# A change to a kernel

A Trainium2 kernel in raw Bass for eight cores. Each change is traced through the code before it is run; then its result is given, and at the end why.

## The inputs

From the reference program:

~~~python
kernel_name = 'mk_seq_postln_d1_jaxref_1024_fc5a3f'
def setup_inputs(seed: int = 0):
    np.random.seed(seed)
    _w = jnp.asarray
    def _L0_attn_setup():
        import jax, jax.numpy as jnp
        import numpy as np
        NUM_HEADS = 16
        key = jax.random.key(seed)
        ks = jax.random.split(key, 9)
        B, L, D = (8, 1024, 1024)
        H, dk, dv = (NUM_HEADS, 64, 64)
        s = 0.02
        return {'x': jax.random.normal(ks[0], (B, L, D), dtype=jnp.float32), 'Wq': jax.random.normal(ks[1], (D, H * dk), dtype=jnp.float32) * s, 'bq': jax.random.normal(ks[2], (H * dk,), dtype=jnp.float32) * s, 'Wk': jax.random.normal(ks[3], (D, H * dk), dtype=jnp.float32) * s, 'bk': jax.random.normal(ks[4], (H * dk,), dtype=jnp.float32) * s, 'Wv': jax.random.normal(ks[5], (D, H * dv), dtype=jnp.float32) * s, 'bv': jax.random.normal(ks[6], (H * dv,), dtype=jnp.float32) * s, 'Wo': jax.random.normal(ks[7], (H * dv, D), dtype=jnp.float32) * s, 'bo': jax.random.normal(ks[8], (D,), dtype=jnp.float32) * s}
    _L0_attn_in = _L0_attn_setup()
    def _L0_ffn_setup():
        import jax, jax.numpy as jnp
        import numpy as np
        EPS = 1e-05
        def _quantize(W):
            gamma = jnp.mean(jnp.abs(W))
            return jnp.clip(jnp.round(W / (gamma + EPS)), -1.0, 1.0)
        key = jax.random.key(seed)
        k_x, k_w1, k_b1, k_w2, k_b2 = jax.random.split(key, 5)
        n_embd = 1024
        d_ff = 4 * n_embd
        B, S = (4, 4096)
        bound1 = 1.0 / np.sqrt(n_embd)
        bound2 = 1.0 / np.sqrt(d_ff)
        x = jax.random.normal(k_x, (B, S, n_embd), dtype=jnp.float32)
        W1 = jax.random.uniform(k_w1, (d_ff, n_embd), jnp.float32, -bound1, bound1)
        b1 = jax.random.uniform(k_b1, (d_ff,), jnp.float32, -bound1, bound1)
        W2 = jax.random.uniform(k_w2, (n_embd, d_ff), jnp.float32, -bound2, bound2)
        b2 = jax.random.uniform(k_b2, (n_embd,), jnp.float32, -bound2, bound2)
        return {'x': x, 'W1': W1, 'b1': b1, 'W2': W2, 'b2': b2}
    _L0_ffn_in = _L0_ffn_setup()
    _d = {
        "L0_attn_x": _L0_attn_in["x"],
        "L0_attn_Wq": _L0_attn_in["Wq"],
        "L0_attn_bq": _L0_attn_in["bq"],
        "L0_attn_Wk": _L0_attn_in["Wk"],
        "L0_attn_bk": _L0_attn_in["bk"],
        "L0_attn_Wv": _L0_attn_in["Wv"],
        "L0_attn_bv": _L0_attn_in["bv"],
        "L0_attn_Wo": _L0_attn_in["Wo"],
        "L0_attn_bo": _L0_attn_in["bo"],
        "L0_ffn_W1": _L0_ffn_in["W1"],
        "L0_ffn_b1": _L0_ffn_in["b1"],
        "L0_ffn_W2": _L0_ffn_in["W2"],
        "L0_ffn_b2": _L0_ffn_in["b2"],
    }
    _x0 = _d["L0_attn_x"]
    _d["L0_attn_x"] = jax.random.normal(jax.random.fold_in(jax.random.key(seed), 1), (2, 8192, 1024), dtype=_x0.dtype)
    del _x0
    return _d
~~~

## The kernel

This version passes the check below. Parts that the changes do not touch are left out, as marked.

~~~python
import numpy as np
import concourse.bass as bass
import concourse.mybir as mybir
from concourse.bass_utils import run_bass_kernel_spmd
from contextlib import ExitStack
F32 = mybir.dt.float32
BF16 = mybir.dt.bfloat16
AF = mybir.ActivationFunctionType
ALU = mybir.AluOpType
AX = mybir.AxisListType
AP = bass.AP
NB = 4
NP = 8
STEPS = 64
HSTEPS = NP * STEPS
TOTAL = NB * HSTEPS
DRAIN = 3
PTR = 10
QR = 3
WR = 6
CR = 4
OR = 4
O_AT = 28
SOFT_SCALE = float(2.0 ** -10)
LN_EPS = 1e-5
QN = 4096 * 1024
RECS = 8
X_LAG = 30
NORM_LAG = 3
EARLY = 3
LN_GAP = 13
RATE = 3.22
EXP_SLOTS = 4.2
PAUSE = 8
def slots_of(group):
    return {"f2": 64, "s": 1}.get(group[0], 16)
def ffn_groups(h, first=0):
    return ([("o", h, t) for t in range(first, 4)] + [("f1", h, i) for i in range(16)]
            + [("f2", h, i) for i in range(4)])
PRO = ([("k", 0, m) for m in range(4)] + [("q", 0, 0)] + [("v", 0, f) for f in range(4)])
WSUM = {("v", 1, 3): ("s", 0, 0), ("q", 2, 1): ("s", 0, 1)}
ATT = ([("q", 0, m) for m in range(1, 4)] + [("k", h, m) for h in range(1, 4) for m in range(4)]
       + [("v", h, f) for h in range(1, 4) for f in range(4)]
       + [("q", h, m) for h in range(1, 4) for m in range(4)]
       + [g for h in range(3) for g in ffn_groups(h)] + [("o", NB - 1, t) for t in range(EARLY)])
ATT = [x for g in ATT for x in ([g, WSUM[g]] if g in WSUM else [g])]
E1 = 8
TAIL = ([("e1", NB - 1, i) for i in range(E1 // 2)] + [("o", NB - 1, 3)]
        + [("e1", NB - 1, i) for i in range(E1 // 2, E1)] + [("f1", NB - 1, i) for i in range(E1, 16)]
        + [("g1", NB - 1, i) for i in range(E1)] + [("f2", NB - 1, i) for i in range(4)])
HIDDEN = {"e1": (0, 384), "f1": (0, 512), "g1": (384, 512)}
GROUPS = PRO + ATT + TAIL
GIDX = {g: i for i, g in enumerate(GROUPS)}
NPRO, NATT = len(PRO), len(PRO) + len(ATT)
UNITS = [(p, g, (b + i) % 2, odd) for p in range(NB * NP) for b in range(16) for i in range(2)
         for g in (2 * b, 2 * b + 1) for odd in range(2)]
def value_count(p, g):
    return 64 * p + 4 * (g // 2) + 3 + g % 2
def is_switch(group, k):
    return k % 8 == 4 if group[0] == "f2" else k == 8
def plan():
    due, after = [0.0] * len(UNITS), TOTAL + 2.0
    for u in reversed(range(len(UNITS))):
        p, g, _, _ = UNITS[u]
        due[u] = min(STEPS * p + 2 * g + PTR - 2 + 0.67, after)
        after = due[u] - (2.3 if u % 128 == 0 else 0.34)
    rows, at, sums = [], {}, {}
    clock, last_exp, exp_before = 0.0, 0.0, 0.0
    u, value_free = 0, 0.0
    G, k, filler_free, filler_step = NPRO, 0, 0.0, 1
    credit = 0.0
    for s in range(TOTAL + DRAIN):
        row, kind = [], ""
        if s < TOTAL:
            clock = max(clock, exp_before + 0.5) + 1
            exp_before, last_exp = last_exp, max(last_exp, clock + 1.2) + EXP_SLOTS
            credit = min(credit + RATE, 4.5)
        else:
            credit = 99.0
        while credit >= 1:
            value = (u < len(UNITS) and s >= STEPS * UNITS[u][0] + 2 * UNITS[u][1] + 3 and clock >= value_free
                     and not (kind == "value" and u % 8 == 4))
            fill = s < TOTAL and G < NATT and s >= filler_step and clock >= filler_free
            if fill:
                switch = is_switch(GROUPS[G], k)
                if kind == "fill" and switch:
                    fill = False
                if k == slots_of(GROUPS[G]) - 1 and (clock < value_free or u % 128 > 120):
                    fill = False
            if value and (not fill or due[u] <= s + len(row) / 3):
                row.append(UNITS[u])
                kind = "value"
                u += 1
                if u % 128 == 0:
                    value_free = clock + 1 + PAUSE
                    sums[u // 128 - 1] = s
            elif fill:
                row.append(G)
                kind = "fill"
                at.setdefault(G, []).append(s)
                k += 1
                if k == slots_of(GROUPS[G]):
                    G, k, filler_free = G + 1, 0, clock + 1 + PAUSE
                    name, h, i = GROUPS[G]
                    if name == "o":
                        filler_step = HSTEPS * h + STEPS * (2 * i + 2) + O_AT
                        if h > 0:
                            filler_step = max(filler_step, at[GIDX["f2", h - 1, i // 2 * 2 + 1]][-1] + X_LAG)
# ... lines 109 to 117 left out
SLOTS, FILL_AT, SUMS_AT = plan()
ENDS = {FILL_AT[G][-1]: G for G in range(NPRO, NATT)}
SUMS_TAKEN = {s: p for p, s in SUMS_AT.items()}
NORM_OF = {next((t for t in range(s + NORM_LAG, s + NORM_LAG + 3) if t in SUMS_TAKEN), s + NORM_LAG): G
           for s, G in ENDS.items()}
def bank(G):
    if G < NPRO:
        return G % 3, G - 3
    if G < NATT:
        return 0, (G - 1 if G > NPRO else 6)
    i = G - NATT
    return i % 3, (G - 3 if i >= 3 else G - 1 if i == 0 else -1)
BY_ACT = {G for G in range(NATT, len(GROUPS)) if GROUPS[G][0] in HIDDEN}
TAKEN = {G: 2 * sum(1 for k in range(G) if (k in BY_ACT) == (G in BY_ACT)) for G in range(len(GROUPS))}
def side_plan():
    ends, taken = set(ENDS), set(SUMS_AT.values())
    norm, prep = {}, {}
    def is_free(s, long):
        near = (s - 1, s, s + 1, s + 2) if long else (s - 1, s, s + 1)
        return not (s in norm or any(n in ends or n in taken for n in near))
# ... lines 138 to 141 left out
                s += 1
            norm[s] = (p, k)
            s += 1
    s = 6
    for i in range(128):
        while not is_free(s, i >= 64) or i >= 64 and s + 1 in norm:
            s += 1
# ... lines 149 to 151 left out
NORM, PREP = side_plan()
NORMED = {p: s for s, (p, k) in NORM.items() if k == RECS + 1}
assert all(NORMED[NP * h + 2 * t + 1] < FILL_AT[GIDX["o", h, t]][0] for _, h, t in ATT if _ == "o")
QUANT_AT = {i - 64: s for s, i in PREP.items() if i >= 64}
SUMMED = {i // 32: s for s, i in PREP.items() if i in (31, 63)}
assert all(SUMMED[w] + 4 < FILL_AT[GIDX["s", 0, w]][0] < QUANT_AT[32 * w] for w in range(2))
CHUNKS = [c for G, (kind, h, i) in enumerate(GROUPS)
          for c in ([(G, i, True)] if kind in HIDDEN else
                    [(G, 16 + (i % 2) * 8 + k, k == 7) for k in range(8)] if kind == "f2" else [])]
CHUNK = {}
for number, (G, _, _) in enumerate(CHUNKS):
    CHUNK.setdefault(G, number)
CHUNK_INC = [sum(1 for _, _, last in CHUNKS[:c + 1] if not last) for c in range(len(CHUNKS))]
def chunk_use(c, last):
    at, i = FILL_AT[CHUNKS[c][0]], CHUNKS[c][1]
    return at[15 * last] if i < 16 else at[i % 8 * 8 + 7 * last]
assert all(QUANT_AT[2 * c + 1] + 10 < chunk_use(c, 0) for c in range(32))
STAGED = [g for g in PRO + ATT if g[0] == "q" or (g[0] in "kv" and g[1] >= 1)]
SIDX = {g: i for i, g in enumerate(STAGED)}
def staged_count(n, ring):
    return sum(32 if STAGED[k][0] == "q" else 16 for k in range(n + 1) if k % ring == n % ring)
SR = 3
KV_AT = 26
def build_nc():
    nc = bass.Bass("TRN2", target_bir_lowering=False)
    def dram(name, shape, dtype=F32, kind="ExternalInput"):
        return nc.dram_tensor(name, shape, dtype, kind=kind)
    xh = dram("x", [2048, 1024])
    xth = dram("xT", [NB, 128, 4096])
    wh = {k: dram(n, [128, 8192]) for k, n in (("q", "Wq"), ("k", "Wk"), ("v", "Wv"))}
# ... lines 182 to 192 left out
    def alloc(name, shape, dtype):
        at = off[0]
        nbytes = shape[-1] * (2 if dtype == BF16 else 4)
        off[0] = at + ((nbytes + 31) // 32) * 32
        assert off[0] <= 229344, f"sbuf overflow at {name}: {off[0]}"
        return nc.alloc_sbuf_tensor_at(name, shape, dtype, offset=at)
    K = alloc("K", [128, 4096], BF16)
    V = alloc("V", [128, 8192], BF16)
    Q = alloc("Q", [128, QR * 1024], BF16)
    PT = alloc("PT", [128, PTR * 1024], BF16)
# ... lines 203 to 226 left out
    W = {"k": alloc("Wk_sb", [128, 8192], BF16), "v": alloc("Wv_sb", [128, 8192], BF16)}
    C0 = off[0]
    W["q"] = alloc("Wq_sb", [128, 8192], BF16)
    xT = [alloc(f"xT{i}", [128, 4096], BF16) for i in range(3)]
    bk_bc = alloc("bk_bc", [128, 1024], F32)
    bq_bc = alloc("bq_bc", [128, 1024], F32)
    off[0] = A0
    Wo = alloc("Wo_sb", [128, 8192], BF16)
# ... lines 235 to 240 left out
    with ExitStack() as es:
        E = es.enter_context
        psS = E(nc.psum_tensor("psS", [128, 2048], F32))
        psO = E(nc.psum_tensor("psO", [128, 1024], F32))
        psF = E(nc.psum_tensor("psF", [128, 1024], F32))
        def sem(name):
            return E(nc.semaphore(name))
        sW = {k: sem(f"sW{k}") for k in "kqvo"}
        sXT = [sem(f"sXT{i}") for i in range(3)]
        sBias, sBias2 = sem("sBias"), sem("sBias2")
        sStg = [sem(f"sStg{i}") for i in range(SR)]
        sQ = [sem(f"sQ{i}") for i in range(QR)]
# ... lines 253 to 260 left out
        pS, pV, pF, pW, pX = sem("pS"), sem("pV"), sem("pF"), sem("pW"), sem("pX")
        pT = sem("pT")
        aExp, aEv = sem("aExp"), sem("aEv")
        vInit, vEv, vO, vRec, vMul = sem("vInit"), sem("vEv"), sem("vO"), sem("vRec"), sem("vMul")
# ... lines 265 to 267 left out
        blk = E(nc.Block())
        def out_banks(G):
            i = bank(G)[0]
            if i == 0:
                return psF[:, 0:512], psF[:, 512:1024]
            at = (i - 1) * 1024
            return psS[:, at:at + 512], psS[:, at + 512:at + 1024]
        @blk.gpsimd
        def _(e):
            def load_xt(h):
                e.dma_start(xT[h % 3][:, :], AP(xth, h * 524288, [[4096, 128], [1, 4096]])
                            ).then_inc(sXT[h % 3], 16)
            def load_w(k):
                e.dma_start(W[k][:, :], wh[k].ap()[:, :]).then_inc(sW[k], 16)
            e.memset(mhalf[:, :], -0.5).then_inc(gInit, 1)
            load_xt(0)
            load_w("k")
            load_w("q")
            load_w("v")
            load_xt(1)
            load_xt(2)
            def load_x1(h, t):
                if h > 0:
                    e.wait_ge(sY[t], 16 * h)
                e.dma_start(x1[:, t * 1024:t * 1024 + 1024],
                            AP(xh, (h * 512 + t * 128) * 1024, [[1024, 128], [1, 1024]])).then_inc(sX1[t], 16)
            def add_bo(h, t):
                e.wait_ge(sX1[t], 16 * (h + 1))
                e.tensor_tensor(x1[:, t * 1024:t * 1024 + 1024], x1[:, t * 1024:t * 1024 + 1024],
                                bo_bc[:, :], ALU.add).then_inc(gBo, 1)
            def add_b2(h, t):
                e.wait_ge(vLn1, 4 * h + t + 1)
                e.tensor_tensor(x1[:, t * 1024:t * 1024 + 1024], x1[:, t * 1024:t * 1024 + 1024],
                                b2_bc[:, :], ALU.add).then_inc(gB2, 1)
            def inverse_std(t, n):
                inverse[0] += 1
                e.wait_ge(vMv, inverse[0])
                if inverse[0] > 1:
                    e.wait_ge(gRstd, inverse[0] - 1)
                e.tensor_scalar(vareps[:, 0:n], AP(mv, 2 * t + 1, [[8, 128], [2, n]]), LN_EPS, None, ALU.add
                                ).then_inc(gVar, 1)
                e.wait_ge(gVar, inverse[0])
                e.tensor_tensor(rstd[:, t:t + n], vareps[:, 0:n], mhalf[:, 0:n], ALU.pow).then_inc(gRstd, 1)
# ... lines 311 to 313 left out
            for s in range(TOTAL):
# ... lines 315 to 318 left out
                if s in ENDS:
                    kind, h, i = GROUPS[ENDS[s]]
                    if (kind, h, i) == ("q", 0, 3):
                        e.wait_ge(pF, ENDS[s] + 1)
                        load_xt(3)
                    if kind == "v" and 4 * (h - 1) + i < 8:
                        m = 4 * (h - 1) + i
                        if m == 0:
                            e.wait_ge(pF, GIDX["k", 3, 3] + 1)
                        e.dma_start(Wo[:, m * 1024:m * 1024 + 1024],
                                    AP(woh, m * 131072, [[1024, 128], [1, 1024]])).then_inc(sW["o"], 16)
                    if kind == "q" and h == 1:
                        load_x1(0, i)
# ... lines 332 to 350 left out
        def _(e):
            e.dma_start(bk_bc[:, :], AP(bkh, 0, [[0, 128], [1, 1024]])).then_inc(sBias, 16)
            e.dma_start(bq_bc[:, :], AP(bqh, 0, [[0, 128], [1, 1024]])).then_inc(sBias, 16)
            e.dma_start(bvc[:, :], bvh.ap()[:, :]).then_inc(sBias, 16)
            e.dma_start(b1c[:, :], b1h.ap()[:, :]).then_inc(sBias, 16)
            def store_stage(G):
                kind, h, m = GROUPS[G]
                e.wait_ge(vEv, 2 * G + 2)
                n = SIDX[kind, h, m]
                at = (n % SR) * 1024
                if kind == "v":
                    e.dma_start(AP(vsh, (8 * h + 2 * m) * 65536, [[512, 128], [65536, 2], [1, 512]]),
                                stg[:, at:at + 1024]).then_inc(sStg[n % SR], 16)
                    return
                if kind == "k":
                    e.dma_start(AP(ksh, (4 * h + m) * 131072, [[1024, 128], [1, 1024]]),
                                stg[:, at:at + 1024]).then_inc(sStg[n % SR], 16)
                    return
                for par in range(2):
                    e.dma_start(AP(qsh, (8 * h + 2 * m + par) * 65536, [[1024, 64], [1, 1024]]),
                                stg[64 * par:64 * par + 64, at:at + 1024]).then_inc(sStg[n % SR], 16)
            def load_q(p):
                h, j = p // NP, p % NP
                n = SIDX["q", h, j // 2]
                e.wait_ge(sStg[n % SR], staged_count(n, SR))
                if p >= QR:
                    e.wait_ge(pS, STEPS * (p - QR + 1))
                for par in range(2):
                    e.dma_start(Q[64 * par:64 * par + 64, (p % QR) * 1024:(p % QR) * 1024 + 1024],
                                AP(qsh, (8 * h + j) * 65536, [[1024, 64], [1, 1024]])).then_inc(sQ[p % QR], 16)
# ... lines 381 to 394 left out
            def load_chunk(c):
# ... lines 396 to 401 left out
                else:
                    e.wait_ge(pF, GIDX["q", 3, 3] + 1)
                i = CHUNKS[c][1]
                if i < 16:
# ... lines 406 to 410 left out
            def prep_load(i):
                if i >= CR:
                    e.wait_ge(vPrep, i - CR + 1)
                src = w1h if i % 64 < 32 else w2h
                e.dma_start(Wch[:, (i % CR) * 1024:(i % CR) * 1024 + 1024],
                            AP(src, (i % 32) * 131072, [[1024, 128], [1, 1024]])
                            ).then_inc(sWch[i % CR], 16)
            def prep_store(i):
                e.wait_ge(vPrep, i + 1)
                dst = wq1h if i % 64 < 32 else wq2h
                e.dma_start(AP(dst, (i % 32) * 131072, [[1024, 128], [1, 1024]]),
                            qout[:, (i % OR) * 1024:(i % OR) * 1024 + 1024]).then_inc(sQw[i % OR], 16)
            def transpose_x1(h, t):
                e.wait_ge(vX1bf, 4 * h + t + 1)
                e.dma_start_transpose(AP(x1T, t * 128, [[4096, 128], [512, 8], [1, 128]]),
                                      x1bf[t % 2][:, :]).then_inc(sX1T[t % 2], 16)
            def store_y(h, t):
                e.wait_ge(vY, 4 * h + t + 1)
                e.dma_start(AP(yh, (h * 512 + t * 128) * 1024, [[1024, 128], [1, 1024]]),
                            x1[:, t * 1024:t * 1024 + 1024]).then_inc(sY[t], 16)
            store_stage(GIDX["q", 0, 0])
            load_q(0)
            load_q(1)
            e.wait_ge(pS, 1)
            e.dma_start(bo_bc[:, :], AP(boh, 0, [[0, 128], [1, 1024]])).then_inc(sBias2, 16)
            e.dma_start(b2_bc[:, :], AP(b2h, 0, [[0, 128], [1, 1024]])).then_inc(sBias2, 16)
            for i in range(CR):
                prep_load(i)
            chunk = 0
            for s in range(TOTAL):
                if s in ENDS:
                    G = ENDS[s]
# ... lines 443 to 482 left out
            for t in (2, 3):
                for half in range(2):
                    e.wait_ge(vY, 4 * NB - 1 + (t - 2) * 2 + half)
                    e.dma_start(AP(yh, ((NB - 1) * 512 + t * 128) * 1024 + half * 512, [[1024, 128], [1, 512]]),
                                x1[:, t * 1024 + half * 512:t * 1024 + half * 512 + 512]).then_inc(sY[t], 16)
            for t in range(4):
                e.wait_ge(sY[t], 16 * NB + (16 if t >= 2 else 0))
        @blk.tensor
        def _(e):
            def group_wait(G, second):
                prev = bank(G)[1]
                if prev >= 0:
                    e.wait_ge(aEv if prev in BY_ACT else vEv, TAKEN[prev] + 1 + second)
            def proj_operands(G, tile, kc, lo, hi):
                kind, h, i = GROUPS[G]
                w, x = W[kind], xT[h % 3]
                if kind == "v":
                    at = kc * 1024 + (2 * i + tile) * 128
                    return w[lo:hi, at:at + 128], x[lo:hi, kc * 512:kc * 512 + 512]
                at = kc * 1024 + tile * 512
                return x[lo:hi, kc * 512 + i * 128:kc * 512 + i * 128 + 128], w[lo:hi, at:at + 512]
            def out_operands(G, tile, m, lo, hi):
                t, at = GROUPS[G][2], m * 1024 + tile * 512
                return A2[lo:hi, m * 512 + t * 128:m * 512 + t * 128 + 128], Wo[lo:hi, at:at + 512]
            def ffn1_operands(G, tile, kc, lo, hi):
                first, end = HIDDEN[GROUPS[G][0]]
                at = tile * 1024 + kc * 128
                return (ring[CHUNK[G] % WR][lo:hi, at:at + 128],
                        x1T[lo:hi, kc * 512 + first:kc * 512 + end])
            def ffn2_operands(G, tile, oc, lo, hi):
                _, h, i = GROUPS[G]
                c = CHUNK[G] + oc // 4
                at = oc * 512 + (i // 2 * 2 + tile) * 128
                return hT[lo:hi, at:at + 128], ring[c % WR][lo:hi, (oc % 4) * 512:(oc % 4) * 512 + 512]
            def sum_operands(G, tile, kc, lo, hi):
                w = GROUPS[G][2]
                return ones[lo:hi, :], gacc[lo:hi, w:w + 1]
            OPERANDS = {"s": sum_operands, "k": proj_operands, "q": proj_operands, "v": proj_operands, "o": out_operands,
                        "e1": ffn1_operands, "f1": ffn1_operands, "g1": ffn1_operands, "f2": ffn2_operands}
            def group_inputs(G):
                kind, h, i = GROUPS[G]
                if kind in "kqv" and (i == 0 or G == NPRO):
                    e.wait_ge(sXT[h % 3], 16 * (h // 3 + 1))
                    e.wait_ge(sW[kind], 16)
                if kind == "s":
                    e.wait_ge(vGacc, i + 1)
                if kind == "o":
                    if i == 0:
                        e.wait_ge(sW["o"], 16 * 8)
                    e.wait_ge(vMul, 2 * (NP * h + 2 * i + 2))
                if kind in HIDDEN:
                    if i == 0 or (kind, h, i) == ("f1", NB - 1, E1):
                        e.wait_ge(sX1T[0], 32 * (h + 1))
                        e.wait_ge(sX1T[1], 32 * (h + 1) - (16 if kind == "e1" else 0))
                    c = CHUNK[G]
                    e.wait_ge(sRing[c % WR], 16 * (c // WR + 1))
                if kind == "f2" and i == 0:
                    e.wait_ge(aEv if G - 1 in BY_ACT else vEv, TAKEN[G - 1] + 2)
            def chunk_input(G, oc):
                c = CHUNK[G] + oc // 4
                e.wait_ge(sRing[c % WR], 16 * (c // WR + 1))
            switches = [0]
            def filler_slots(G):
                kind = GROUPS[G][0]
                n = slots_of(GROUPS[G])
                X, Y = out_banks(G)
                def one(tile, kc, upper, out):
                    lo = 64 * upper
                    st, mv_ = OPERANDS[kind](G, tile, kc, lo, lo + 64)
                    first = k == 0
                    return e.matmul(out[:, 0:1] if kind == "s" else out, st, mv_, start=first, stop=(k == n - 1), tile_position=(lo, 0))
# ... lines 554 to 582 left out
            def whole_group(G):
                kind = GROUPS[G][0]
                n = slots_of(GROUPS[G]) // 2
                X, Y = out_banks(G)
                group_inputs(G)
                for kc in range(n):
# ... lines 589 to 596 left out
                    if kc == n - 1:
                        mm.then_inc(pF, 1)
                    elif kind == "f2" and kc % 4 == 3:
                        mm.then_inc(pW, 1)
            def last_group(G):
                order = [(0, 0), (0, 1)] + [x for k in range(6) for x in ((0, k + 2), (1, k))] + [(1, 6), (1, 7)]
                X, Y = out_banks(G)
                group_inputs(G)
                for tile, c in order:
# ... lines 606 to 612 left out
                    if c == 7:
                        mm.then_inc(pF if tile else pT, 1)
                    elif tile == 1:
                        mm.then_inc(pW, 1)
            def filler():
                for G in range(NPRO, NATT):
                    yield from filler_slots(G)
            def scores(s):
                p, r = s // STEPS, s % STEPS
                h, g, half = p // NP, r // 2, r % 2
                if r == 0:
                    e.wait_ge(sQ[p % QR], 32 * (p // QR + 1))
                if p % NP == 0 and h >= 1 and r % 16 == 0:
                    e.wait_ge(sK[r // 16], 16 * h)
                if s == 0:
                    e.wait_ge(vEv, 2 * NPRO)
                at, q = (s % 2) * 1024, (p % QR) * 1024 + half * 512
                mm = e.matmul(psS[:, at:at + 512], K[0:64, g * 128:g * 128 + 128], Q[0:64, q:q + 512],
                              start=True, stop=True, tile_position=(0, 0))
                if s >= 2:
                    mm._wait_ge(aExp, s - 1)
                e.matmul(psS[:, at + 512:at + 1024], K[64:128, g * 128:g * 128 + 128], Q[64:128, q:q + 512],
                         start=True, stop=True, tile_position=(64, 0)).then_inc(pS, 1)
            side_now, done_units = [0], [0]
            def values(s, p, g, side, odd):
                h, m, fb, first = p // NP, g // 8, g % 8, side == g // 2 % 2
                if g == 0 and first and odd == 0 and p >= 1:
                    e.wait_ge(vO, p)
                if p % NP == 0 and h >= 1 and fb == 0 and first and odd == 0:
                    e.wait_ge(sV[m], 32 * h)
                if s >= TOTAL:
                    e.wait_ge(aExp, STEPS * p + 2 * g + 2)
                v = ((2 * m + odd) * 8 + fb) * 128
                def one(half, upper):
                    lo, at = 64 * upper, ((STEPS * p + 2 * g + half) % PTR) * 1024 + odd * 512
                    return e.matmul(psO[:, half * 512:half * 512 + 512], V[lo:lo + 64, v:v + 128],
                                    PT[lo:lo + 64, at:at + 512], start=(g == 0 and first and odd == 0),
                                    stop=(g == 31 and not first and odd == 1), tile_position=(lo, 0))
                mm = one(0, side)
                if side != side_now[0]:
                    mm._wait_ge(pV, done_units[0])
                    side_now[0] = side
                last = one(1, 1 - side)
                if odd == 1:
                    last.then_inc(pV, 1)
                    done_units[0] += 1
# ... lines 659 to 675 left out
        def _(e):
            e.wait_ge(vInit, 1)
            e.activation(warm[0:1, 8:16], warm[0:1, 0:8], AF.Exp)
            for s in range(TOTAL):
                if s >= PTR and s % 2 == 0:
                    e.wait_ge(pV, value_count((s - PTR) // STEPS, (s - PTR) % STEPS // 2))
                e.activation(PT[:, (s % PTR) * 1024:(s % PTR) * 1024 + 1024],
                             psS[:, (s % 2) * 1024:(s % 2) * 1024 + 1024], AF.Exp, scale=SOFT_SCALE
                             )._wait_ge(pS, s + 1).then_inc(aExp, 1)
            for G in range(NATT, len(GROUPS)):
                if G in BY_ACT:
                    kind, _, i = GROUPS[G]
                    first, end = HIDDEN[kind]
                    e.wait_ge(pF, G + 1)
                    for tile, ps in enumerate(out_banks(G)):
                        oc = 2 * i + tile
# ... lines 692 to 694 left out
        def _(e):
            own = [0]
            def done(ins):
                own[0] += 1
                ins.then_inc(vOwn, 1)
                e.wait_ge(vOwn, own[0])
            e.memset(warm[0:1, 0:8], 0.0).then_inc(vInit, 1)
            e.memset(ones[:, :], 1.0)
            e.memset(AP(V, 64, [[8192, 128], [128, 64], [1, 64]]), 1.0)
            def threshold(G, w):
                X, Y = out_banks(G)
                e.wait_ge(pF, G + 1)
                e.tensor_copy(gsum[:, w:w + 1], X[:, 0:1]).then_inc(vEv, 1)
                e.wait_ge(vEv, TAKEN[G] + 1)
                e.tensor_tensor(gsum[:, w:w + 1], Y[:, 0:1], gsum[:, w:w + 1], ALU.add).then_inc(vEv, 1)
                e.wait_ge(vEv, TAKEN[G] + 2)
                c1, c2 = 0.5 / QN, 0.5 * LN_EPS
                e.tensor_scalar(thr[:, 2 * w:2 * w + 1], gsum[:, w:w + 1], c1, c2, ALU.mult, ALU.add)
                done(e.tensor_scalar(thr[:, 2 * w + 1:2 * w + 2], gsum[:, w:w + 1], -c1, -c2, ALU.mult, ALU.add))
            def evacuate(G):
                kind, h, i = GROUPS[G]
                if kind == "s":
                    threshold(G, i)
                    return
                X, Y = out_banks(G)
                e.wait_ge(pF, G + 1)
                for tile, ps in enumerate((X, Y)):
                    if kind in "kqv":
                        n, at = SIDX.get((kind, h, i)), i * 1024 + tile * 512
                        if n is None:
                            dst = (K[:, at:at + 512] if kind == "k" else
                                   AP(V, (2 * i + tile) * 128, [[8192, 128], [1024, 8], [1, 64]]))
                        else:
                            if n >= SR and tile == 0:
                                e.wait_ge(sStg[n % SR], staged_count(n - SR, SR))
                            dst = stg[:, (n % SR) * 1024 + tile * 512:(n % SR) * 1024 + tile * 512 + 512]
                        if kind == "v":
                            ins = e.tensor_scalar(dst, ps, bvc[:, 2 * i + tile:2 * i + tile + 1], None, ALU.add)
                        else:
                            bias = bk_bc if kind == "k" else bq_bc
                            ins = e.tensor_tensor(dst, ps, bias[:, tile * 512:tile * 512 + 512], ALU.add)
                    elif kind == "o":
                        if tile == 0:
                            e.wait_ge(gBo, 4 * h + i + 1)
                        at = i * 1024 + tile * 512
                        ins = e.tensor_tensor(x1[:, at:at + 512], ps, x1[:, at:at + 512], ALU.add)
                    elif kind == "f1":
                        oc = 2 * i + tile
                        ins = e.tensor_scalar(hT[:, oc * 512:oc * 512 + 512], ps, b1c[:, oc:oc + 1], 0.0,
                                              ALU.add, ALU.max)
                    else:
                        t = i // 2 * 2 + tile
                        if i % 2 == 0:
                            e.wait_ge(gB2, 4 * h + t + 1)
                        at = t * 1024 + (i % 2) * 512
                        ins = e.tensor_tensor(x1[:, at:at + 512], ps, x1[:, at:at + 512], ALU.add)
                    ins.then_inc(vEv, 1)
                if kind == "o":
                    half_moments(G, i, 0)
                    half_moments(G, i, 1)
                    moments((i,))
                if kind == "f2":
                    half_moments(G, i // 2 * 2, i % 2)
                    half_moments(G, i // 2 * 2 + 1, i % 2)
                    if i % 2 == 1:
                        moments((i - 1, i))
            def half_moments(G, t, half):
                e.wait_ge(vEv, TAKEN[G] + 1 + (half if GROUPS[G][0] == "o" else t % 2))
                if half == 0 and moved[0] > 0:
                    e.wait_ge(vMv, moved[0])
                at = t * 1024 + half * 512
                e.bn_stats(stats[:, t * 12 + half * 6:t * 12 + half * 6 + 6], x1[:, at:at + 512]).then_inc(vSt, 1)
                halves[0] += 1
            def moments(tiles):
                e.wait_ge(vSt, halves[0])
                for t in tiles:
                    ins = e.bn_aggr(mv[:, 2 * t:2 * t + 2], stats[:, t * 12:t * 12 + 12])
                ins.then_inc(vMv, 1)
                moved[0] += 1
                e.wait_ge(vMv, moved[0])
            moved, halves, normed = [0], [0], [0]
            def norm1(h, t):
                normed[0] += 1
                e.wait_ge(gRstd, normed[0])
                k = 2 * h + t // 2
                if k >= 1:
                    e.wait_ge(sX1T[t % 2], 16 * k)
                x = x1[:, t * 1024:t * 1024 + 1024]
                e.tensor_scalar(x1bf[t % 2][:, :], x, mv[:, 2 * t:2 * t + 1], rstd[:, t:t + 1],
                                ALU.subtract, ALU.mult).then_inc(vX1bf, 1)
                e.wait_ge(vX1bf, 4 * h + t + 1)
                e.tensor_scalar(x, x, mv[:, 2 * t:2 * t + 1], rstd[:, t:t + 1],
                                ALU.subtract, ALU.mult).then_inc(vLn1, 1)
            def norm2(h, t):
                if t % 2 == 0:
                    normed[0] += 1
                e.wait_ge(gRstd, normed[0])
                x = x1[:, t * 1024:t * 1024 + 1024]
                e.tensor_scalar(x, x, mv[:, 2 * t:2 * t + 1], rstd[:, t:t + 1],
                                ALU.subtract, ALU.mult).then_inc(vY, 1)
            def normalize(G):
                kind, h, i = GROUPS[G]
                if kind == "o":
                    norm1(h, i)
                elif kind == "f2" and i % 2 == 1:
                    norm2(h, i - 1)
                    norm2(h, i)
# ... lines 802 to 820 left out
            def take_sums(p):
                e.wait_ge(pV, STEPS * (p + 1))
                if p >= 1:
                    e.wait_ge(vMul, 2 * p)
                e.tensor_copy(o_sb[:, 0:512], psO[:, 0:512])
                e.tensor_copy(o_sb[:, 512:1024], psO[:, 512:1024]).then_inc(vO, 1)
            def invert(p, k):
                last = p == NB * NP - 1
                if k == 0:
                    e.wait_ge(pV if last else vO, 64 * (p + 1) if last else p + 1)
                if last and k == 0:
                    e.wait_ge(vMul, 2 * p)
                c = k * (1024 // RECS)
                sums = psO if last else o_sb
                e.reciprocal(rec[:, c:c + 1024 // RECS], sums[64:128, c:c + 1024 // RECS]).then_inc(vRec, 1)
            def divide(p, par):
                if par == 0:
                    e.wait_ge(vRec, RECS * (p + 1))
                e.tensor_tensor(AP(A2, par * 64 * 4096 + (p % NP) * 64, [[4096, 64], [512, 8], [1, 64]]),
                                AP(psO if p == NB * NP - 1 else o_sb, par, [[1024, 64], [2, 8], [16, 64]]),
                                AP(rec, par, [[1024, 64], [2, 8], [16, 64]]), ALU.mult).then_inc(vMul, 1)
            def normalize_queries(p, k):
                if k < RECS:
                    invert(p, k)
                else:
                    divide(p, k - RECS)
# ... lines 847 to 870 left out
            G = len(GROUPS) - 1
            for t, ps, ready, count in ((2, out_banks(G)[0], pT, 1), (3, out_banks(G)[1], pF, G + 1)):
                at = t * 1024 + 512
                e.wait_ge(ready, count)
                e.tensor_tensor(x1[:, at:at + 512], ps, x1[:, at:at + 512], ALU.add).then_inc(vEv, 1)
                half_moments(G, t, 1)
                moments((t,))
# ... lines 878 to 884 left out
ENDS_OF = {GROUPS[G]: s for s, G in ENDS.items()}
def kernel(L0_attn_x, L0_attn_Wq, L0_attn_bq, L0_attn_Wk, L0_attn_bk,
           L0_attn_Wv, L0_attn_bv, L0_attn_Wo, L0_attn_bo,
           L0_ffn_W1, L0_ffn_b1, L0_ffn_W2, L0_ffn_b2):
    def f32(a):
        return np.ascontiguousarray(np.asarray(a, dtype=np.float32))
    def rows(w):
        return f32(f32(w).reshape(8, 128, 1024).transpose(1, 0, 2).reshape(128, 8192))
    x = f32(L0_attn_x).reshape(16384, 1024)
    com = dict(
        Wq=rows(L0_attn_Wq), Wk=rows(L0_attn_Wk), Wv=rows(L0_attn_Wv), Wo=f32(f32(L0_attn_Wo).reshape(8, 128, 1024)),
        bq=f32(L0_attn_bq), bk=f32(L0_attn_bk), bo=f32(L0_attn_bo), b2=f32(L0_ffn_b2),
        bv=f32(f32(L0_attn_bv).reshape(8, 128).T), b1=f32(f32(L0_ffn_b1).reshape(32, 128).T),
        W1=f32(f32(L0_ffn_W1).reshape(32, 128, 8, 128).transpose(0, 3, 2, 1).reshape(32, 128, 1024)),
# ... lines 899 to 910 left out
~~~

## The check

Each version is built for the chip and then run in the instruction-level simulator with its race detector on. The run must end, and the outputs must be finite and agree with the reference within bounds. A version can fail by a data race, a semaphore race, a deadlock, NaN or inf, wrong values, a read of memory that it has not written, or a refusal by the build. The simulator fills memory that was never written with NaN and refuses most reads of bytes that still belong to an earlier tile.

## Change 1, to the kernel above

~~~diff
--- before.py
+++ after.py
@@ -1,3 +1,4 @@
+import math
 import numpy as np
 import concourse.bass as bass
 import concourse.mybir as mybir
@@ -29,17 +30,21 @@
 NORM_LAG = 3
 EARLY = 3
 LN_GAP = 13
-RATE = 3.22
+URGENT_RATE = 4.0
+RATE = 3.26
 EXP_SLOTS = 4.2
+PREP_AT = 30
 PAUSE = 8
 def slots_of(group):
     return {"f2": 64, "s": 1}.get(group[0], 16)
 def ffn_groups(h, first=0):
     return ([("o", h, t) for t in range(first, 4)] + [("f1", h, i) for i in range(16)]
             + [("f2", h, i) for i in range(4)])
-PRO = ([("k", 0, m) for m in range(4)] + [("q", 0, 0)] + [("v", 0, f) for f in range(4)])
+PRO = [("q", 0, 0), ("v", 0, 0), ("kh", 0, 0), ("kh", 0, 1)]
+URGENT = [("v", 0, 1), ("kh", 0, 2), ("kh", 0, 3), ("v", 0, 2), ("v", 0, 3)]
+LANDED = {("v", 0, 1): 2, ("kh", 0, 2): 11, ("v", 0, 2): 15, ("v", 0, 3): 20}
 WSUM = {("v", 1, 3): ("s", 0, 0), ("q", 2, 1): ("s", 0, 1)}
-ATT = ([("q", 0, m) for m in range(1, 4)] + [("k", h, m) for h in range(1, 4) for m in range(4)]
+ATT = (URGENT + [("q", 0, m) for m in range(1, 4)] + [("k", h, m) for h in range(1, 4) for m in range(4)]
        + [("v", h, f) for h in range(1, 4) for f in range(4)]
        + [("q", h, m) for h in range(1, 4) for m in range(4)]
        + [g for h in range(3) for g in ffn_groups(h)] + [("o", NB - 1, t) for t in range(EARLY)])
@@ -54,6 +59,8 @@
 NPRO, NATT = len(PRO), len(PRO) + len(ATT)
 UNITS = [(p, g, (b + i) % 2, odd) for p in range(NB * NP) for b in range(16) for i in range(2)
          for g in (2 * b, 2 * b + 1) for odd in range(2)]
+def key_chunk(p, g):
+    return (g % 4, g // 4) if p == 0 else (g // 8, g % 8)
 def value_count(p, g):
     return 64 * p + 4 * (g // 2) + 3 + g % 2
 def is_switch(group, k):
@@ -67,19 +74,23 @@
     rows, at, sums = [], {}, {}
     clock, last_exp, exp_before = 0.0, 0.0, 0.0
     u, value_free = 0, 0.0
-    G, k, filler_free, filler_step = NPRO, 0, 0.0, 1
-    credit = 0.0
+    G, k, filler_free, filler_step = NPRO, 0, 0.0, LANDED[GROUPS[NPRO]]
+    taken = {GIDX["v", 0, 0]: 0.0}
+    credit, since = 0.0, 0
     for s in range(TOTAL + DRAIN):
-        row, kind = [], ""
+        row, kind, since = [], "", since + 1
         if s < TOTAL:
             clock = max(clock, exp_before + 0.5) + 1
             exp_before, last_exp = last_exp, max(last_exp, clock + 1.2) + EXP_SLOTS
-            credit = min(credit + RATE, 4.5)
+            assert s < STEPS // 2 or GIDX["kh", 0, 3] in taken and clock >= taken[GIDX["kh", 0, 3]]
+            credit = min(credit + (URGENT_RATE if GROUPS[G] in URGENT else RATE), 4.5)
         else:
             credit = 99.0
         while credit >= 1:
             value = (u < len(UNITS) and s >= STEPS * UNITS[u][0] + 2 * UNITS[u][1] + 3 and clock >= value_free
-                     and not (kind == "value" and u % 8 == 4))
+                     and not (u % 8 == 4 and since == 0))
+            if value and UNITS[u][0] == 0:
+                value = clock >= taken.get(GIDX["v", 0, key_chunk(0, UNITS[u][1])[1] // 2], math.inf)
             fill = s < TOTAL and G < NATT and s >= filler_step and clock >= filler_free
             if fill:
                 switch = is_switch(GROUPS[G], k)
@@ -87,21 +98,24 @@
                     fill = False
                 if k == slots_of(GROUPS[G]) - 1 and (clock < value_free or u % 128 > 120):
                     fill = False
-            if value and (not fill or due[u] <= s + len(row) / 3):
+            late = 1.0 if u % 8 == 4 and since < 2 else 0.0
+            if value and (not fill or due[u] + late <= s + len(row) / 3):
                 row.append(UNITS[u])
-                kind = "value"
+                kind, since = "value", 0
                 u += 1
                 if u % 128 == 0:
                     value_free = clock + 1 + PAUSE
                     sums[u // 128 - 1] = s
             elif fill:
                 row.append(G)
-                kind = "fill"
+                kind, since = "fill", since + 1
                 at.setdefault(G, []).append(s)
                 k += 1
                 if k == slots_of(GROUPS[G]):
-                    G, k, filler_free = G + 1, 0, clock + 1 + PAUSE
+                    taken[G] = clock + 1 + PAUSE
+                    G, k, filler_free = G + 1, 0, taken[G]
                     name, h, i = GROUPS[G]
+                    filler_step = max(filler_step, LANDED.get(GROUPS[G], 0))
                     if name == "o":
                         filler_step = HSTEPS * h + STEPS * (2 * i + 2) + O_AT
                         if h > 0:
@@ -124,7 +138,7 @@
     if G < NPRO:
         return G % 3, G - 3
     if G < NATT:
-        return 0, (G - 1 if G > NPRO else 6)
+        return 0, G - 1
     i = G - NATT
     return i % 3, (G - 3 if i >= 3 else G - 1 if i == 0 else -1)
 BY_ACT = {G for G in range(NATT, len(GROUPS)) if GROUPS[G][0] in HIDDEN}
@@ -142,7 +156,7 @@
                 s += 1
             norm[s] = (p, k)
             s += 1
-    s = 6
+    s = PREP_AT
     for i in range(128):
         while not is_free(s, i >= 64) or i >= 64 and s + 1 in norm:
             s += 1
@@ -166,7 +180,7 @@
     at, i = FILL_AT[CHUNKS[c][0]], CHUNKS[c][1]
     return at[15 * last] if i < 16 else at[i % 8 * 8 + 7 * last]
 assert all(QUANT_AT[2 * c + 1] + 10 < chunk_use(c, 0) for c in range(32))
-STAGED = [g for g in PRO + ATT if g[0] == "q" or (g[0] in "kv" and g[1] >= 1)]
+STAGED = [g for g in ATT if g[0] == "q" or (g[0] in "kv" and g[1] >= 1)]
 SIDX = {g: i for i, g in enumerate(STAGED)}
 def staged_count(n, ring):
     return sum(32 if STAGED[k][0] == "q" else 16 for k in range(n + 1) if k % ring == n % ring)
@@ -277,13 +291,17 @@
             def load_xt(h):
                 e.dma_start(xT[h % 3][:, :], AP(xth, h * 524288, [[4096, 128], [1, 4096]])
                             ).then_inc(sXT[h % 3], 16)
-            def load_w(k):
-                e.dma_start(W[k][:, :], wh[k].ap()[:, :]).then_inc(sW[k], 16)
+            def load_cols(k, first, n):
+                e.dma_start(W[k][:, first:first + n], AP(wh[k], first, [[8192, 128], [1, n]])).then_inc(sW[k], 16)
             e.memset(mhalf[:, :], -0.5).then_inc(gInit, 1)
             load_xt(0)
-            load_w("k")
-            load_w("q")
-            load_w("v")
+            load_cols("q", 0, 8192)
+            load_cols("v", 0, 2048)
+            load_cols("k", 0, 4096)
+            load_cols("v", 2048, 2048)
+            load_cols("k", 4096, 4096)
+            load_cols("v", 4096, 2048)
+            load_cols("v", 6144, 2048)
             load_xt(1)
             load_xt(2)
             def load_x1(h, t):
@@ -321,7 +339,7 @@
                     if (kind, h, i) == ("q", 0, 3):
                         e.wait_ge(pF, ENDS[s] + 1)
                         load_xt(3)
-                    if kind == "v" and 4 * (h - 1) + i < 8:
+                    if kind == "v" and h >= 1 and 4 * (h - 1) + i < 8:
                         m = 4 * (h - 1) + i
                         if m == 0:
                             e.wait_ge(pF, GIDX["k", 3, 3] + 1)
@@ -428,10 +446,7 @@
                 e.wait_ge(vY, 4 * h + t + 1)
                 e.dma_start(AP(yh, (h * 512 + t * 128) * 1024, [[1024, 128], [1, 1024]]),
                             x1[:, t * 1024:t * 1024 + 1024]).then_inc(sY[t], 16)
-            store_stage(GIDX["q", 0, 0])
-            load_q(0)
-            load_q(1)
-            e.wait_ge(pS, 1)
+            e.wait_ge(pS, PREP_AT - 6)
             e.dma_start(bo_bc[:, :], AP(boh, 0, [[0, 128], [1, 1024]])).then_inc(sBias2, 16)
             e.dma_start(b2_bc[:, :], AP(b2h, 0, [[0, 128], [1, 1024]])).then_inc(sBias2, 16)
             for i in range(CR):
@@ -495,12 +510,13 @@
                     e.wait_ge(aEv if prev in BY_ACT else vEv, TAKEN[prev] + 1 + second)
             def proj_operands(G, tile, kc, lo, hi):
                 kind, h, i = GROUPS[G]
-                w, x = W[kind], xT[h % 3]
+                w, x = W[kind[0]], xT[h % 3]
                 if kind == "v":
-                    at = kc * 1024 + (2 * i + tile) * 128
+                    at = i * 2048 + kc * 256 + tile * 128
                     return w[lo:hi, at:at + 128], x[lo:hi, kc * 512:kc * 512 + 512]
-                at = kc * 1024 + tile * 512
-                return x[lo:hi, kc * 512 + i * 128:kc * 512 + i * 128 + 128], w[lo:hi, at:at + 512]
+                half, m = (i // 2, i % 2 * 2 + tile) if kind == "kh" else (tile, i)
+                at = half * 4096 + kc * 512
+                return x[lo:hi, kc * 512 + m * 128:kc * 512 + m * 128 + 128], w[lo:hi, at:at + 512]
             def out_operands(G, tile, m, lo, hi):
                 t, at = GROUPS[G][2], m * 1024 + tile * 512
                 return A2[lo:hi, m * 512 + t * 128:m * 512 + t * 128 + 128], Wo[lo:hi, at:at + 512]
@@ -517,13 +533,18 @@
             def sum_operands(G, tile, kc, lo, hi):
                 w = GROUPS[G][2]
                 return ones[lo:hi, :], gacc[lo:hi, w:w + 1]
-            OPERANDS = {"s": sum_operands, "k": proj_operands, "q": proj_operands, "v": proj_operands, "o": out_operands,
+            OPERANDS = {"s": sum_operands, "k": proj_operands, "kh": proj_operands, "q": proj_operands, "v": proj_operands, "o": out_operands,
                         "e1": ffn1_operands, "f1": ffn1_operands, "g1": ffn1_operands, "f2": ffn2_operands}
             def group_inputs(G):
                 kind, h, i = GROUPS[G]
-                if kind in "kqv" and (i == 0 or G == NPRO):
+                if kind in "kqv" and i == 0:
                     e.wait_ge(sXT[h % 3], 16 * (h // 3 + 1))
-                    e.wait_ge(sW[kind], 16)
+                if kind == "q" and G == 0:
+                    e.wait_ge(sW["q"], 16)
+                if kind == "kh" and i % 2 == 0:
+                    e.wait_ge(sW["k"], 16 * (i // 2 + 1))
+                if kind == "v" and h == 0:
+                    e.wait_ge(sW["v"], 16 * (i + 1))
                 if kind == "s":
                     e.wait_ge(vGacc, i + 1)
                 if kind == "o":
@@ -620,22 +641,29 @@
             def scores(s):
                 p, r = s // STEPS, s % STEPS
                 h, g, half = p // NP, r // 2, r % 2
-                if r == 0:
-                    e.wait_ge(sQ[p % QR], 32 * (p // QR + 1))
+                if r == 0 and p >= 2:
+                    e.wait_ge(sQ[p % QR], 32 * (p // QR + (p % QR == 2)))
                 if p % NP == 0 and h >= 1 and r % 16 == 0:
                     e.wait_ge(sK[r // 16], 16 * h)
-                if s == 0:
-                    e.wait_ge(vEv, 2 * NPRO)
+                if s in (0, 4):
+                    e.wait_ge(vEv, TAKEN[GIDX["kh", 0, s // 4]] + 2)
+                if s == STEPS // 2:
+                    e.wait_ge(vEv, TAKEN[GIDX["kh", 0, 3]] + 2)
+                m, fb = key_chunk(p, g)
+                k = m * 1024 + fb * 128
                 at, q = (s % 2) * 1024, (p % QR) * 1024 + half * 512
-                mm = e.matmul(psS[:, at:at + 512], K[0:64, g * 128:g * 128 + 128], Q[0:64, q:q + 512],
+                mm = e.matmul(psS[:, at:at + 512], K[0:64, k:k + 128], Q[0:64, q:q + 512],
                               start=True, stop=True, tile_position=(0, 0))
                 if s >= 2:
                     mm._wait_ge(aExp, s - 1)
-                e.matmul(psS[:, at + 512:at + 1024], K[64:128, g * 128:g * 128 + 128], Q[64:128, q:q + 512],
+                e.matmul(psS[:, at + 512:at + 1024], K[64:128, k:k + 128], Q[64:128, q:q + 512],
                          start=True, stop=True, tile_position=(64, 0)).then_inc(pS, 1)
             side_now, done_units = [0], [0]
             def values(s, p, g, side, odd):
-                h, m, fb, first = p // NP, g // 8, g % 8, side == g // 2 % 2
+                h, first = p // NP, side == g // 2 % 2
+                m, fb = key_chunk(p, g)
+                if p == 0 and g % 8 == 0 and first and odd == 0:
+                    e.wait_ge(vEv, TAKEN[GIDX["v", 0, g // 8]] + 2)
                 if g == 0 and first and odd == 0 and p >= 1:
                     e.wait_ge(vO, p)
                 if p % NP == 0 and h >= 1 and fb == 0 and first and odd == 0:
@@ -711,15 +739,31 @@
                 c1, c2 = 0.5 / QN, 0.5 * LN_EPS
                 e.tensor_scalar(thr[:, 2 * w:2 * w + 1], gsum[:, w:w + 1], c1, c2, ALU.mult, ALU.add)
                 done(e.tensor_scalar(thr[:, 2 * w + 1:2 * w + 2], gsum[:, w:w + 1], -c1, -c2, ALU.mult, ALU.add))
+            def first_queries(G):
+                e.wait_ge(pF, G + 1)
+                for p in range(2):
+                    lo = 64 * p
+                    for tile, ps in enumerate(out_banks(G)):
+                        at = p * 1024 + tile * 512
+                        for half in (0, 64):
+                            ins = e.tensor_tensor(Q[half:half + 64, at:at + 512], ps[lo:lo + 64, :],
+                                                  bq_bc[lo:lo + 64, tile * 512:tile * 512 + 512], ALU.add)
+                    ins.then_inc(vEv, 1)
             def evacuate(G):
                 kind, h, i = GROUPS[G]
                 if kind == "s":
                     threshold(G, i)
                     return
+                if G == 0:
+                    first_queries(G)
+                    return
                 X, Y = out_banks(G)
                 e.wait_ge(pF, G + 1)
                 for tile, ps in enumerate((X, Y)):
-                    if kind in "kqv":
+                    if kind == "kh":
+                        at = (i % 2 * 2 + tile) * 1024 + i // 2 * 512
+                        ins = e.tensor_tensor(K[:, at:at + 512], ps, bk_bc[:, i // 2 * 512:i // 2 * 512 + 512], ALU.add)
+                    elif kind in "kqv":
                         n, at = SIDX.get((kind, h, i)), i * 1024 + tile * 512
                         if n is None:
                             dst = (K[:, at:at + 512] if kind == "k" else
@@ -888,11 +932,11 @@
            L0_ffn_W1, L0_ffn_b1, L0_ffn_W2, L0_ffn_b2):
     def f32(a):
         return np.ascontiguousarray(np.asarray(a, dtype=np.float32))
-    def rows(w):
-        return f32(f32(w).reshape(8, 128, 1024).transpose(1, 0, 2).reshape(128, 8192))
+    def blocks(w, n):
+        return f32(f32(w).reshape(8, 128, n, 1024 // n).transpose(1, 2, 0, 3).reshape(128, 8192))
     x = f32(L0_attn_x).reshape(16384, 1024)
     com = dict(
-        Wq=rows(L0_attn_Wq), Wk=rows(L0_attn_Wk), Wv=rows(L0_attn_Wv), Wo=f32(f32(L0_attn_Wo).reshape(8, 128, 1024)),
+        Wq=blocks(L0_attn_Wq, 2), Wk=blocks(L0_attn_Wk, 2), Wv=blocks(L0_attn_Wv, 4), Wo=f32(f32(L0_attn_Wo).reshape(8, 128, 1024)),
         bq=f32(L0_attn_bq), bk=f32(L0_attn_bk), bo=f32(L0_attn_bo), b2=f32(L0_ffn_b2),
         bv=f32(f32(L0_attn_bv).reshape(8, 128).T), b1=f32(f32(L0_ffn_b1).reshape(32, 128).T),
         W1=f32(f32(L0_ffn_W1).reshape(32, 128, 8, 128).transpose(0, 3, 2, 1).reshape(32, 128, 1024)),
~~~

### Trace

1. Hunks in order.
 - Constants: `URGENT_RATE`, `RATE` 3.26, `PREP_AT` 30; `PRO` shrinks to q(0,0), v(0,0), kh(0,0), kh(0,1), so NPRO=4. `URGENT` joins `ATT`.
 - `key_chunk`: a new order of key blocks for p=0.
 - `plan`: `taken`, `since`, `LANDED`, an assert for s ≥ 32.
 - `bank`: first filler's predecessor is `G - 1`. `side_plan` starts at 30. `STAGED` drops q(0,0).
 - GpSimd: `load_w` becomes `load_cols`: one q DMA, four v DMAs, two k DMAs, on `sW[k]`. The Wo condition gains `h >= 1`.
 - Sync queue: `store_stage(q,0,0)`, `load_q(0)`, `load_q(1)` removed; `pS` wait becomes 24.
 - Tensor: operand offsets, `group_inputs` counts, `scores` and `values` waits.
 - Vector: `first_queries` writes Q slots 0 and 1; kh evacuation into K.
 - Host: `blocks` layouts.

2. Weight layout. `blocks(w, 2)` gives per partition [half][kc][512]; the operand uses `half * 4096 + kc * 512`. For v, `blocks(w, 4)` gives [i][kc][256]; the operand uses `i * 2048 + kc * 256 + tile * 128`, ending at 6144+1792+128+128 = 8192. The DMA slices (4096 columns for k, 2048 for v) are exactly these blocks, so indices agree.

3. K coverage. kh(0,0) has half 0 and m = 0, 1; kh(0,1) has m = 2, 3. Evacuation writes `(i % 2 * 2 + tile) * 1024 + i // 2 * 512`: offsets 0, 1024, then 2048, 3072, then +512 for i = 2, 3. Scores at s=0 read g=0, K[0:128]; s=2 reads g=1, m=1, K[1024:1152]; s=4 reads m=2, after `TAKEN[kh(0,1)] + 2` = 8. s=32 gives g=16, fb=4, column 512, after kh(0,3). Does PE deadlock there? The planner's assert demands kh(0,3) finished and taken by s=32, so its matmuls precede the wait on PE. Every read is covered.

4. V coverage at p=0. fb = g//4, so the wait on `("v", 0, g // 8)` at g = 0, 8, 16, 24 covers fb pairs 0-1, 2-3, 4-5, 6-7, matching group i with fb = 2i + tile. Softmax sums are order independent, and key and value use the same `key_chunk`. This closes.

5. Q. `first_queries` takes PSUM rows 64p to 64p+63 plus `bq_bc` rows of the same start and writes both Q halves, which is what two `load_q` DMAs had done. One PSUM and one SBUF input are legal for the Vector engine. Counts: two `vEv` increments, as `TAKEN` expects. Scores at s=0 wait for 6, after both. For p=2, `32 * (0 + 1)` = 32; p=3 uses slot 0, `32 * 1`, its first DMA pair; p=5 uses slot 2, 32·2. The counts agree with the two removed loads. The wait that covers `bq_bc` is not in the printed lines.

6. psS handover. G=1 uses psS[0:1024], G=2 psS[1024:2048]. s=0 waits `TAKEN[2] + 2` = 6, so both groups are evacuated. Closed by that line.

7. psF handover. G=0 is in psF, and G=3 (kh(0,1)) has bank 0 and prev 0. `group_wait(G, second)` waits `TAKEN[0] + 1 + second`, that is 1 for X and 2 for Y. What does count 1 mean after the change? Ordinary `evacuate` increments once per tile. `first_queries` increments once per p: the first increment follows rows 0-63 of both X and Y, and the p=1 pass then still reads `ps[64:128]` of X = psF[:, 0:512].

8. Nothing printed between orders that p=1 read of X against G=3. G=1 and G=2 have no predecessors, and kh i=1 adds no input wait. So a wait for 1 lets PE write X while VectorE may be reading rows 64-127 of the same bank. The calls of `group_wait` in `whole_group` are left out, so exactly where the two waits stand is unseen; with the usual one per tile, this is an unordered pair. In ordinary timing two projection groups lie between, so the p=1 reads are probably over by then. It stands as a possible data race.

9. The weight semaphores. GpSimd issues, with no wait between them, `load_cols("v", 0, 2048)`, `load_cols("k", 0, 4096)`, `load_cols("v", 2048, 2048)`, `load_cols("k", 4096, 4096)`, then the last two v slices. All v slices raise `sW["v"]` to a total of 64, both k slices `sW["k"]` to 32. PE for G=1 waits `e.wait_ge(sW["v"], 16 * (i + 1))` = 16, and for G=2 waits `sW["k"]` ≥ 16.

10. Can another increment satisfy 16? The Trainium skill's page "DMA: Bandwidth & Descriptors" says each participating engine posts its own +1 as its share lands, that two DMAs in flight on one semaphore can let a threshold pass before the earlier one has landed, and that engines are not ordered with each other. With fifteen engines done on v slice 0 and one already done on v slice 1, the sum is 16 while one engine's share of slice 0 is missing. The same holds for k at 16, and for v at 32 and 48.

11. Does a wait or program order exclude this? Issue order on GpSimd is the only relation, and that is not completion order. `LANDED` only delays fillers by step numbers in the planner; it is not synchronisation, and G=1 and G=2 have no such delay. The base version had one DMA per `sW["k"]`, `sW["q"]` and `sW["v"]`, and full totals elsewhere, such as `16 * 8` for Wo. The partial thresholds are new.

12. Remaining places. `kind in "kqv"` is false for "kh", but G=0 has already waited on sXT[0]. The `h >= 1` guard keeps v(0,f) from loading Wo with negative m. Bank for G=4 is 0 with prev 3, in sequence. SBUF allocation does not grow. `load_q(2)` uses SIDX 0 for q(0,1), consistent with the new `STAGED`.

13. Weighing. The partial waits on `sW["v"]` and `sW["k"]` can be met by mixed increments of several DMAs in flight, and the first of them stands at G=1, before the psF reuse at G=3. The psF overlap is second. Layouts and waits elsewhere agree. The forecast is a semaphore race at the first weight wait, with a data race on psF as the alternative.

Verdict before the run: it fails with a semaphore race (chance of passing: 12 in 100).

### Result

The version failed with a semaphore race.

~~~text
SemaphoreRace: PE (I-1574) waits for semaphore $102 sWv >= 16, which can be met by Pool (I-95) (incremented it to 16) and also by Pool (I-100) (incremented it to 64): on hardware the wait may pass after either.
~~~

## Trying a fix

Steps 9 to 11 found this: PE (I-1574) waits for sWv >= 16, while all v slices, among them Pool (I-95) and (I-100), raise sWv, to 64. sWk has the slip too. Each slice needs its own semaphore. Steps 7 and 8's early vEv release needs per-tile increments.

~~~diff
--- before.py
+++ after.py
@@ -260,5 +260,5 @@
         def sem(name):
             return E(nc.semaphore(name))
-        sW = {k: sem(f"sW{k}") for k in "kqvo"}
+        sW = {k: sem(f"sW{k}") for k in ("q0", "k0", "k4096", "v0", "v2048", "v4096", "v6144", "o")}
         sXT = [sem(f"sXT{i}") for i in range(3)]
         sBias, sBias2 = sem("sBias"), sem("sBias2")
@@ -293,5 +293,6 @@
                             ).then_inc(sXT[h % 3], 16)
             def load_cols(k, first, n):
-                e.dma_start(W[k][:, first:first + n], AP(wh[k], first, [[8192, 128], [1, n]])).then_inc(sW[k], 16)
+                e.dma_start(W[k][:, first:first + n], AP(wh[k], first, [[8192, 128], [1, n]])
+                            ).then_inc(sW[f"{k}{first}"], 16)
             e.memset(mhalf[:, :], -0.5).then_inc(gInit, 1)
             load_xt(0)
@@ -541,9 +542,9 @@
                     e.wait_ge(sXT[h % 3], 16 * (h // 3 + 1))
                 if kind == "q" and G == 0:
-                    e.wait_ge(sW["q"], 16)
+                    e.wait_ge(sW["q0"], 16)
                 if kind == "kh" and i % 2 == 0:
-                    e.wait_ge(sW["k"], 16 * (i // 2 + 1))
+                    e.wait_ge(sW[f"k{i // 2 * 4096}"], 16)
                 if kind == "v" and h == 0:
-                    e.wait_ge(sW["v"], 16 * (i + 1))
+                    e.wait_ge(sW[f"v{i * 2048}"], 16)
                 if kind == "s":
                     e.wait_ge(vGacc, i + 1)
@@ -742,7 +743,7 @@
             def first_queries(G):
                 e.wait_ge(pF, G + 1)
-                for p in range(2):
-                    lo = 64 * p
-                    for tile, ps in enumerate(out_banks(G)):
+                for tile, ps in enumerate(out_banks(G)):
+                    for p in range(2):
+                        lo = 64 * p
                         at = p * 1024 + tile * 512
                         for half in (0, 64):
~~~

Each weight semaphore now has one DMA and one total of 16, so no other slice can meet a wait. In first_queries the first vEv increment now follows all four reads of X, and the total stays at two. Four more semaphores are taken. The remaining risks are a left-out line that uses an old sW key, which would stop the build, and an ordering fault in left-out lines that the first message hid. Chance of passing: 77 in 100.

The patched version passed the check.

The pass confirms that one semaphore per weight slice removes the race; the patched version was not run on a chip. It cures the fault, adds no wait and keeps every split load and early start. The note on the patch says that each weight semaphore has one DMA and a total of 16; this is false for `sW["o"]`, which eight DMAs still raise, and whose one printed wait asks for the full `16 * 8`. The new loop order in `first_queries` was not run alone: that it was needed rests on the left-out calls of `group_wait` in `whole_group`, so the pass does not prove it.

## Why change 1 failed

The deciding rule is the message's: different increments that nothing orders must not each be able to meet one wait. The Trainium skill's DMA page supplies the mechanism. In the first kernel Wq, Wk and Wv each came in one DMA on its own semaphore. A chip could be harmed too: the page reports stale data on trn2 from two in-flight DMAs sharing a semaphore.

The trace in hindsight. The forecast was right. Steps 9 to 11 decided it, and the 15 + 1 = 16 arithmetic holds.

Step 11 is false in "full totals elsewhere": the first kernel also waits on part counts, such as `16 * (h // 3 + 1)` on `sXT`, and on `sRing`. The part count on `sXT[0]` is safe because `load_xt(3)` is issued only after a wait on `pF` for a group that follows PE's wait for 16. Partial thresholds are therefore new only for the weights.

Step 13 is loose in "at the first weight wait". Taken literally, that wait is `e.wait_ge(sW["q"], 16)`, fed by one DMA. The step's own earlier sentence places the first partial wait at G=1, and that is the `sWv` wait reported.

Whether step 8's psF overlap is real rests on the left-out `whole_group`. The runs do not settle it: the first stopped at the weight wait, and the patched version reordered the loops of `first_queries` together with the semaphores.

To carry over. When several DMAs raise one semaphore, for example after one load is split, look at each wait that asks for less than the full total. Every increment that it does not count must be ordered after the wait, or after the increments that it counts. Otherwise the threshold does not show which transfer has landed.
